# A change to a kernel

A Trainium2 kernel in Tile for eight cores. Each change is traced through the code before it is run; then its result is given, and at the end why.

## The inputs

From the reference program:

~~~python
kernel_name = 'mk_seq_postln_d2_jaxref_r4_6b682e'
~~~

The reference program's inputs, by name, type and shape, before any split over the cores:

~~~text
L0_attn_x: bfloat16 [8, 1024, 256]
L0_attn_qkv_weight: bfloat16 [768, 256]
L0_attn_proj_weight: bfloat16 [256, 256]
L0_attn_proj_bias: bfloat16 [256]
L0_ffn_router_w: bfloat16 [8, 256]
L0_ffn_router_b: bfloat16 [8]
L0_ffn_experts_inter: bfloat16 [7, 256, 1024]
L0_ffn_experts_out: bfloat16 [7, 1024, 256]
L1_attn_W_q: bfloat16 [256, 256]
L1_attn_W_k: bfloat16 [256, 256]
L1_attn_W_v: bfloat16 [256, 256]
L1_attn_b_q: bfloat16 [256]
L1_attn_b_k: bfloat16 [256]
L1_attn_b_v: bfloat16 [256]
L1_ffn_gate: bfloat16 [8, 256]
L1_ffn_corr_bias: bfloat16 [8]
L1_ffn_w1: bfloat16 [8, 128, 128]
L1_ffn_w2: bfloat16 [8, 128, 128]
L1_ffn_fc1_w: bfloat16 [128, 256]
L1_ffn_fc2_w: bfloat16 [256, 128]
L1_ffn_up_w: bfloat16 [1024, 256]
L1_ffn_down_w: bfloat16 [256, 1024]
~~~

## The kernel

This version passes the check below.

~~~python
from contextlib import ExitStack
import numpy as np
import ml_dtypes
import concourse.bass as bass
from concourse import mybir
from concourse.kernels.custom_comms.mesh import tile_mesh_allgather_device, tile_mesh_alltoall_device
from concourse.replica_groups import get_cc_xor_peer_info
GROUPS = [list(range(8))]
F = mybir.ActivationFunctionType
A = mybir.AluOpType
X = mybir.AxisListType.X
F32, BF, F16 = mybir.dt.float32, mybir.dt.bfloat16, mybir.dt.float16
U32 = mybir.dt.uint32
E = mybir.EngineType
CH = ((0, 1), (1, 1), (2, 2), (4, 2), (6, 1), (7, 1))
S = 160
NS = 7 * S
NK = (NS + 127) // 128
CAP = 1024.0
def input_shard_spec():
    return {}
def _consts():
    eye = np.eye(128)
    tri = np.triu(np.ones((128, 128)), 1)
    ones = np.ones((128, 128))
    blk = np.kron(np.eye(16), np.ones((8, 8)))
    blk16 = np.kron(np.eye(16), np.ones((8, 1)))
    iota = np.tile(np.arange(S)[None, :], (128, 1))
    slot = np.full((128, NK), -5.0)
    for k in range(NK):
        for p in range(128):
            s = k * 128 + p
            if s < NS:
                slot[p, k] = s % S
    i8 = np.tile(np.arange(8)[None, :], (128, 1))
    c16 = np.concatenate([eye, tri, ones, iota], 1).astype(np.float16)
    cb = np.concatenate([eye, ones], 1).astype(ml_dtypes.bfloat16)
    c32 = np.concatenate([blk, blk16, slot, i8, np.full((128, 1), 1e-5), np.full((128, 1), 1e-15 / 1024), np.ones((128, 1))], 1).astype(np.float32)
    lt = (np.arange(8)[None, :] < np.arange(8)[:, None]).astype(np.float32)
    return c16, cb, c32, lt
def kernel(tc, ins, outs):
    nc = tc.nc
    c16n, cbn, c32n, ltn = _consts()
    c16d, cbd, c32d, ltd = (nc.inline_tensor(a, name=n) for a, n in ((c16n, "k16"), (cbn, "kbf"), (c32n, "k32"), (ltn, "klt")))
    out = outs[0]
    with (
        tc.sbuf_pool(name="sb", bufs=1) as sb,
        tc.sbuf_pool(name="wk", bufs=2) as wk,
        ExitStack() as late,
        tc.tile_pool(name="dr", bufs=1, space=bass.MemoryType.DRAM) as dr,
        tc.manual_schedule(engines={E.SP}),
        ExitStack() as man,
    ):
        moe, att, psA = ExitStack(), ExitStack(), ExitStack()
        mp = moe.enter_context(tc.sbuf_pool(name="mp", bufs=1))
        x1p = moe.enter_context(tc.sbuf_pool(name="x1p", bufs=1))
        ap = att.enter_context(tc.sbuf_pool(name="ap", bufs=1))
        ps = [psA.enter_context(tc.psum_pool(name="psA", bufs=1))]
        nmm = [8]
        def mm512():
            return ps[0].tile([128, 512], F32, name="mm", bufs=nmm[0])
        def tr16(dt):
            return mm512()[:].bitcast(dt)
        cnt = [0]
        def ev(eng, o, i, func=F.Copy):
            if eng == "a":
                nc.scalar.activation(o, i, func)
            elif func == F.Relu:
                nc.vector.tensor_scalar(o, i, 0.0, None, op0=A.max)
            else:
                nc.vector.tensor_copy(o, i)
        def evac(o, i, func=F.Copy):
            cnt[0] += 1
            ev("a" if cnt[0] % 2 else "v", o, i, func)
        c16 = sb.tile([128, c16n.shape[1]], F16, name="c16")
        cb = sb.tile([128, cbn.shape[1]], BF, name="cb")
        c32 = sb.tile([128, c32n.shape[1]], F32, name="c32")
        lt = sb.tile([128, 8], F32, name="lt")
        eye16, tri16, ones16, iota16 = (c16[:, a:b] for a, b in ((0, 128), (128, 256), (256, 384), (384, 384 + S)))
        eyeb, onesb = cb[:, 0:128], cb[:, 128:256]
        blk, blk16, slotc, i8c = (c32[:, a:b] for a, b in ((0, 128), (128, 144), (144, 144 + NK), (144 + NK, 152 + NK)))
        epsc = c32[:, 152 + NK : 153 + NK]
        epsd = c32[:, 153 + NK : 154 + NK]
        onec = c32[:, 154 + NK : 155 + NK]
        x = ins["L0_attn_x"]
        qkvw = ap.tile([128, 6, 256], BF, name="qkvw")
        qsrc = ins["L0_attn_qkv_weight"].rearrange("(a p) c -> p a c", p=128)
        nc.scalar.dma_start(out=qkvw[:, 2:6], in_=qsrc[:, 2:6])
        nc.sync.dma_start(out=cb[:], in_=cbd[:, :])
        nc.scalar.preload_act_table_set("natural_log_exp_and_others")
        pid = nc.sync.partition_id()
        xb = ap.tile([128, 8, 256], BF, name="xb")
        xsrc = x[bass.ds(pid, 1)].rearrange("o (p t) c -> p (o t) c", t=8)
        for h in range(2):
            nc.sync.dma_start(out=xb[:, 4 * h : 4 * h + 4], in_=xsrc[:, 4 * h : 4 * h + 4])
        xi = sb.tile([128, 8, 256], BF, name="xi")
        xis = x.rearrange("b (j r) c -> j r b c", r=8)[:, bass.ds(pid, 1)].rearrange("j o b c -> j (o b) c")
        nc.scalar.dma_start(out=qkvw[:, 0:2], in_=qsrc[:, 0:2])
        for h in range(2):
            nc.sync.dma_start(out=xi[:, 4 * h : 4 * h + 4], in_=xis[:, 4 * h : 4 * h + 4])
        nc.sync.dma_start(out=c32[:], in_=c32d[:, :])
        nc.sync.dma_start(out=c16[:], in_=c16d[:, :])
        nc.sync.dma_start(out=lt[:], in_=ltd[bass.ds(pid, 1), :].to_broadcast([128, 8]))
        def load(name, shape, src, pool=None):
            t = (pool or sb).tile(shape, BF, name=name)
            nc.sync.dma_start(out=t[:], in_=src[:] if not isinstance(src, bass.AP) else src)
            return t
        projw = load("projw", [128, 2, 256], ins["L0_attn_proj_weight"].rearrange("(a p) c -> p a c", p=128))
        pb = load("pb", [1, 256], ins["L0_attn_proj_bias"].rearrange("(o c) -> o c", o=1))
        rw = load("rw", [8, 256], ins["L0_ffn_router_w"])
        rb = load("rb", [1, 8], ins["L0_ffn_router_b"].rearrange("(o c) -> o c", o=1))
        wi, wo = [], []
        def load_expert(e):
            wi.append(load(f"wi{e}", [128, 2, 1024], ins["L0_ffn_experts_inter"][e].rearrange("(a p) i -> p a i", p=128), mp))
            wo.append(load(f"wo{e}", [128, 8, 256], ins["L0_ffn_experts_out"][e].rearrange("(a p) c -> p a c", p=128), mp))
        load_expert(0)
        def transposes(dst3, blocks, ident, dt, eng=None):
            P = blocks[0].shape[0]
            t = tr16(dt)
            v = t[:, 0 : len(blocks) * P].rearrange("p (n q) -> p n q", q=P)
            for n, b in enumerate(blocks):
                nc.tensor.transpose(v[:, n, :], b, ident)
            (evac if eng is None else (lambda o, i: ev(eng, o, i)))(dst3, v)
        wqkvT = ap.tile([128, 2, 6, 128], BF, name="wqkvT")
        xbT = ap.tile([128, 2, 8, 128], BF, name="xbT")
        xiT = ap.tile([128, 2, 8, 128], BF, name="xiT")
        for c in range(2):
            transposes(wqkvT[:, c, 2:6], [qkvw[:, a, c * 128 : c * 128 + 128] for a in range(2, 6)], eyeb, BF)
        kk = ap.tile([128, 8, 256], BF, name="kk")
        vv = ap.tile([128, 8, 2, 130], BF, name="vv")
        nc.gpsimd.memset(vv[:, :, :, 128:130], 1.0)
        for h in range(2):
            for c in range(2):
                transposes(xbT[:, c, 4 * h : 4 * h + 4], [xb[:, t, c * 128 : c * 128 + 128] for t in range(4 * h, 4 * h + 4)], eyeb, BF)
        vkp = [mm512() for i in range(2)]
        def vk_acc(t):
            for i in range(2):
                nc.tensor.matmul(vkp[i][:, 0:129], lhsT=kk[:, t, i * 128 : i * 128 + 128], rhs=vv[:, t, i, 0:129], start=(t == 0), stop=(t == 7))
        for t in range(8):
            p = mm512()
            for c in range(2):
                nc.tensor.matmul(p[:], lhsT=xbT[:, c, t], rhs=wqkvT[:, c, 2:6].rearrange("p a q -> p (a q)"), start=(c == 0), stop=(c == 1))
            ev("av"[t % 2], kk[:, t], p[:, 0:256], F.Relu)
            ev("av"[t % 2], vv[:, t, :, 0:128], p[:, 256:512].rearrange("p (i q) -> p i q", i=2), F.Relu)
            if t > 1:
                vk_acc(t - 2)
        vk_acc(6)
        vk_acc(7)
        pay = ap.tile([128, 2, 9], F32, name="pay")
        for i in range(2):
            vm = wk.tile([128, 128], F32, name="vm")
            nc.vector.scalar_tensor_tensor(vm[:], vkp[i][:, 0:128], 1.0 / 1024, blk, op0=A.mult, op1=A.mult)
            nc.vector.reduce_sum(pay[:, i, 0:8], vm[:].rearrange("p (h e) -> p e h", e=8), axis=X)
            nc.vector.tensor_scalar(pay[:, i, 8:9], vkp[i][:, 128:129], 1.0 / 1024, None, op0=A.mult)
        vka = ap.tile([128, 16, 9], F32, name="vka")
        tile_mesh_allgather_device(tc, vka[:].rearrange("p (r i) f -> p r (i f)", r=8), pay[:].rearrange("p i f -> p (i f)"), "R p f -> S p R f", replica_groups=GROUPS)
        hold = sb.tile([1, 8], F32, name="hold")
        nc.sync.dma_start(out=hold[:], in_=vka[0:1, 0, 0:8])
        wq = load("wq", [128, 2, 256], ins["L1_attn_W_q"].rearrange("(a p) c -> p a c", p=128))
        wk_ = load("wk_", [128, 2, 256], ins["L1_attn_W_k"].rearrange("(a p) c -> p a c", p=128))
        wv = load("wv", [128, 2, 256], ins["L1_attn_W_v"].rearrange("(a p) c -> p a c", p=128))
        bq = load("bq", [128, 2], ins["L1_attn_b_q"].rearrange("(a p) -> p a", p=128))
        gate = load("gate", [8, 256], ins["L1_ffn_gate"])
        up = load("up", [128, 8, 256], ins["L1_ffn_up_w"].rearrange("(a p) c -> p a c", p=128))
        fc1 = load("fc1", [128, 256], ins["L1_ffn_fc1_w"])
        fc2 = load("fc2", [128, 2, 128], ins["L1_ffn_fc2_w"].rearrange("(a p) l -> p a l", p=128))
        w1 = load("w1", [128, 8, 128], ins["L1_ffn_w1"].rearrange("e i l -> i e l"))
        load_expert(1)
        w2 = load("w2", [128, 8, 128], ins["L1_ffn_w2"].rearrange("e l i -> l e i"))
        down = load("down", [128, 2, 1024], ins["L1_ffn_down_w"].rearrange("(a p) s -> p a s", p=128))
        for e in range(2, 4):
            load_expert(e)
        bv = load("bv", [128, 256], ins["L1_attn_b_v"].rearrange("(o c) -> o c", o=1).to_broadcast([128, 256]))
        cbias = load("cbias", [128, 8], ins["L1_ffn_corr_bias"].rearrange("(o c) -> o c", o=1).to_broadcast([128, 8]))
        for c in range(2):
            transposes(wqkvT[:, c, 0:2], [qkvw[:, a, c * 128 : c * 128 + 128] for a in range(2)], eyeb, BF)
        qT = ap.tile([128, 2, 8, 128], BF, name="qT")
        for h in range(2):
            for c in range(2):
                transposes(xiT[:, c, 4 * h : 4 * h + 4], [xi[:, t, c * 128 : c * 128 + 128] for t in range(4 * h, 4 * h + 4)], eyeb, BF, "a")
        for h in range(2):
            for i in range(2):
                p = mm512()
                for c in range(2):
                    nc.tensor.matmul(p[:], lhsT=wqkvT[:, c, i], rhs=xiT[:, c, 4 * h : 4 * h + 4].rearrange("p a q -> p (a q)"), start=(c == 0), stop=(c == 1))
                ev("a", qT[:, i, 4 * h : 4 * h + 4].rearrange("p a q -> p (a q)"), p[:], F.Relu)
        projT = sb.tile([128, 2, 2, 128], BF, name="projT")
        for c in range(2):
            transposes(projT[:, c], [projw[:, a, c * 128 : c * 128 + 128] for a in range(2)], eyeb, BF, "a")
        rwT = sb.tile([128, 2, 8], BF, name="rwT")
        transposes(rwT[:], [rw[:, c * 128 : c * 128 + 128] for c in range(2)], eyeb[0:8, 0:8], BF, "a")
        vkx = ap.tile([128, 16, 144], F16, name="vkx")
        blk_h = blk16.unsqueeze(1).to_broadcast([128, 16, 16])
        nc.gpsimd.tensor_tensor(vkx[:, :, 128:144], blk_h, vka[:, :, 8:9].to_broadcast([128, 16, 16]), op=A.mult)
        for h in range(4):
            r = slice(4 * h, 4 * h + 4)
            nc.vector.tensor_tensor(
                vkx[:, r, 0:128].rearrange("p r (h e) -> p r h e", e=8),
                vka[:, r, 0:8].unsqueeze(2).to_broadcast([128, 4, 16, 8]),
                blk16.unsqueeze(1).unsqueeze(3).to_broadcast([128, 4, 16, 8]),
                op=A.mult,
            )
        def ln_stats(src, mv):
            st = wk.tile([128, 6], F32, name="st", bufs=4)
            nc.vector.bn_stats(st[:], src)
            nc.vector.bn_aggr(mv, st[:])
        def ln_rstd(mv, n):
            l = wk.tile([128, 8], F32, name="lnl", bufs=4)
            nc.scalar.activation(l[:, 0:n], mv[:, :, 1], F.Ln, bias=epsc)
            nc.scalar.activation(mv[:, :, 1], l[:, 0:n], F.Exp, scale=-0.5)
        def ln_mul(mv):
            nc.vector.scalar_tensor_tensor(mv[:, :, 0], mv[:, :, 0], -1.0, mv[:, :, 1], op0=A.mult, op1=A.mult)
        def ln_fin(mv, n, mid=None):
            ln_rstd(mv, n)
            if mid is not None:
                mid()
            ln_mul(mv)
        def ln_apply(eng, dst, src, mv):
            if eng == "a":
                nc.scalar.activation(dst, src, F.Identity, bias=mv[:, 0:1], scale=mv[:, 1:2])
            else:
                nc.vector.tensor_scalar(dst, src, mv[:, 1:2], mv[:, 0:1], op0=A.mult, op1=A.add)
        pi = ap.tile([128, 8, 256], F16, name="pi")
        rec = ap.tile([128, 8, 32], F32, name="rec")
        lnd = ap.tile([128, 8, 32], F32, name="lnd")
        x1 = sb.tile([128, 8, 256], F16, name="x1")
        piT = ap.tile([128, 2, 8, 128], F16, name="piT")
        mv1 = sb.tile([128, 8, 2], F32, name="mv1")
        x1T = x1p.tile([128, 2, 8, 128], F16, name="x1T")
        lg = sb.tile([128, 8, 8], F32, name="lg")
        v8 = sb.tile([128, 8, 8], F32, name="v8")
        ix8 = sb.tile([128, 8, 8], U32, name="ix8")
        pps = {}
        def l0_a(g):
            ps_ = []
            for b in (2 * g, 2 * g + 1):
                p = mm512()
                for i in range(2):
                    nc.tensor.matmul(p[:, i * 144 : i * 144 + 144], lhsT=qT[:, i, b], rhs=vkx[:, 2 * b + i], start=True, stop=True)
                ps_.append((b, p[:, 0:288].rearrange("p (i n) -> p i n", i=2)))
            for b, pv in ps_:
                nc.scalar.activation(lnd[:, b].rearrange("p (i n) -> p i n", i=2), pv[:, :, 128:144], F.Ln, bias=epsd)
            nc.scalar.activation(rec[:, 2 * g : 2 * g + 2], lnd[:, 2 * g : 2 * g + 2], F.Exp, scale=-1.0)
            for b, pv in ps_:
                nc.vector.tensor_tensor(
                    pi[:, b].rearrange("p (i h e) -> p i h e", i=2, e=8),
                    pv[:, :, 0:128].rearrange("p i (h e) -> p i h e", e=8),
                    rec[:, b].rearrange("p (i h) -> p i h", i=2).unsqueeze(3).to_broadcast([128, 2, 16, 8]),
                    op=A.mult,
                )
        def pair_T(dst, src, g, eng):
            t = tr16(F16)
            v = t[:, 0:512].rearrange("p (c b q) -> p c b q", c=2, b=2)
            for b in range(2):
                for c in range(2):
                    nc.tensor.transpose(v[:, c, b], src[:, 2 * g + b, c * 128 : c * 128 + 128], eye16)
            ev(eng, dst[:, :, 2 * g : 2 * g + 2], v)
        def l0_c(g):
            pps[g] = []
            for b in (2 * g, 2 * g + 1):
                p = mm512()
                for c in range(2):
                    nc.tensor.matmul(p[:, 0:256], lhsT=piT[:, c, b], rhs=projT[:, c].rearrange("p a q -> p (a q)"), start=(c == 0), stop=False)
                nc.tensor.matmul(p[:, 0:256], lhsT=onesb[0:1, :], rhs=pb[:], start=False, stop=False)
                nc.tensor.matmul(p[:, 0:256], lhsT=eyeb, rhs=xi[:, b], start=False, stop=True)
                pps[g].append((b, p))
            sts = [wk.tile([128, 6], F32, name="st", bufs=4) for k in range(2)]
            for st, (b, p) in zip(sts, pps[g]):
                nc.vector.bn_stats(st[:], p[:, 0:256])
            for st, (b, p) in zip(sts, pps[g]):
                nc.vector.bn_aggr(mv1[:, b], st[:])
            ln_rstd(mv1[:, 2 * g : 2 * g + 2], 2)
        def l0_d(g):
            ln_mul(mv1[:, 2 * g : 2 * g + 2])
            for b, p in pps[g]:
                ln_apply("a", x1[:, b], p[:, 0:256], mv1[:, b])
        def l0_f(g):
            p = mm512()
            for k in range(2):
                b = 2 * g + k
                for c in range(2):
                    nc.tensor.matmul(p[:, k * 8 : k * 8 + 8], lhsT=x1T[:, c, b], rhs=rwT[:, c], start=(c == 0), stop=False)
                nc.tensor.matmul(p[:, k * 8 : k * 8 + 8], lhsT=onesb[0:1, :], rhs=rb[:], start=False, stop=True)
            nc.vector.tensor_copy(lg[:, 2 * g : 2 * g + 2].rearrange("p a b -> p (a b)"), p[:, 0:16])
            for b in (2 * g, 2 * g + 1):
                nc.vector.max(v8[:, b], lg[:, b])
            for b in (2 * g, 2 * g + 1):
                nc.vector.max_index(ix8[:, b], v8[:, b], lg[:, b])
        man.enter_context(tc.manual_schedule(engines={E.PE, E.Activation, E.DVE}))
        wqT = sb.tile([128, 2, 2, 128], BF, name="wqT")
        wkT = sb.tile([128, 2, 2, 128], BF, name="wkT")
        def prep_qk():
            for c in range(2):
                transposes(wqT[:, c], [wq[:, a, c * 128 : c * 128 + 128] for a in range(2)], eyeb, BF, "a")
                transposes(wkT[:, c], [wk_[:, a, c * 128 : c * 128 + 128] for a in range(2)], eyeb, BF, "a")
        M = sb.tile([128, 2, 256], F16, name="M")
        u = sb.tile([128, 2], F32, name="u")
        def prep_M():
            for a in range(2):
                p = mm512()
                for c in range(2):
                    nc.tensor.matmul(p[:, 0:256], lhsT=wqT[:, c, a], rhs=wkT[:, c].rearrange("p a q -> p (a q)"), start=(c == 0), stop=(c == 1))
                nc.scalar.activation(M[:, a], p[:, 0:256], F.Copy, scale=1.0 / 16)
                p = mm512()
                for c in range(2):
                    nc.tensor.matmul(p[:, 0:1], lhsT=wkT[:, c, a], rhs=bq[:, c : c + 1], start=(c == 0), stop=(c == 1))
                nc.scalar.activation(u[:, a : a + 1], p[:, 0:1], F.Copy, scale=1.0 / 16)
        gateT = sb.tile([128, 2, 8], BF, name="gateT")
        w1T = sb.tile([128, 8, 128], BF, name="w1T")
        w2T = sb.tile([128, 8, 128], BF, name="w2T")
        fc1T = sb.tile([128, 2, 128], BF, name="fc1T")
        fc2T = sb.tile([128, 2, 128], BF, name="fc2T")
        upT = sb.tile([128, 2, 8, 128], BF, name="upT")
        downT = sb.tile([128, 8, 2, 128], BF, name="downT")
        fills = [
            prep_qk,
            lambda: transposes(gateT[:], [gate[:, c * 128 : c * 128 + 128] for c in range(2)], eyeb[0:8, 0:8], BF, "a"),
            lambda: transposes(fc1T[:], [fc1[:, c * 128 : c * 128 + 128] for c in range(2)], eyeb, BF, "a"),
            lambda: transposes(fc2T[:], [fc2[:, a] for a in range(2)], eyeb, BF, "a"),
            lambda: transposes(upT[:, 0], [up[:, a, 0:128] for a in range(8)], eyeb, BF, "a"),
            lambda: transposes(upT[:, 1], [up[:, a, 128:256] for a in range(8)], eyeb, BF, "a"),
            lambda: transposes(w1T[:], [w1[:, e] for e in range(8)], eyeb, BF, "a"),
            lambda: transposes(w2T[:], [w2[:, e] for e in range(8)], eyeb, BF, "a"),
            lambda: transposes(downT[:, 0:4].rearrange("p k a q -> p (k a) q"), [down[:, a, k * 128 : k * 128 + 128] for k in range(4) for a in range(2)], eyeb, BF, "a"),
            lambda: transposes(downT[:, 4:8].rearrange("p k a q -> p (k a) q"), [down[:, a, k * 128 : k * 128 + 128] for k in range(4, 8) for a in range(2)], eyeb, BF, "a"),
        ]
        def fill(n=1):
            for f in fills[:n]:
                f()
            del fills[:n]
        stages = dict(
            A=l0_a,
            B=lambda g: pair_T(piT, pi, g, "a"),
            C=l0_c,
            D=l0_d,
            E=lambda g: pair_T(x1T, x1, g, "v"),
            F=l0_f,
            W=lambda g: fill(),
        )
        for step in "A0 A1 A2 B0 A3 B1 C0 B2 C1 D0 B3 C2 E0 D1 C3 F0 E1 D2 F1 E2 D3 F2 E3 F3".split():
            stages[step[0]](int(step[1]))
        att.close()
        gp = moe.enter_context(tc.sbuf_pool(name="gp", bufs=1, reuse_waits="tile"))
        B88 = [128, 8, 8]
        sh = sb.tile(B88, F32, name="sh")
        nc.vector.tensor_tensor(sh[:], lg[:], v8[:, :, 0:1].to_broadcast(B88), op=A.subtract)
        ex = sb.tile(B88, F32, name="ex")
        nc.scalar.activation(ex[:], sh[:], F.Exp)
        fill(6)
        i8b = i8c.unsqueeze(1).to_broadcast(B88)
        m0 = sb.tile(B88, F32, name="m0")
        nc.vector.tensor_tensor(m0[:], i8b, ix8[:, :, 0:1].to_broadcast(B88), op=A.is_equal)
        m1 = sb.tile(B88, F32, name="m1")
        nc.vector.tensor_tensor(m1[:], i8b, ix8[:, :, 1:2].to_broadcast(B88), op=A.is_equal)
        nc.vector.tensor_tensor(m0[:], m0[:], m1[:], op=A.add)
        nc.vector.tensor_tensor(m0[:], m0[:], ex[:], op=A.mult)
        mk = sb.tile(B88, F16, name="mk")
        nc.vector.tensor_scalar(mk[:], m0[:], 0.0, None, op0=A.is_gt)
        sm = sb.tile([128, 8], F32, name="sm")
        nc.vector.reduce_sum(sm[:], ex[:], axis=X)
        rs = sb.tile([128, 8], F32, name="rs")
        nc.vector.reciprocal(rs[:], sm[:])
        ws = sb.tile(B88, F32, name="ws")
        nc.vector.tensor_tensor(ws[:], m0[:], rs[:].unsqueeze(2).to_broadcast(B88), op=A.mult)
        mka = sb.tile([128, 8, 64], F16, name="mka")
        tile_mesh_allgather_device(tc, mka[:], mk[:].rearrange("p a b -> p (a b)"), "R p f -> S p R f", replica_groups=GROUPS)
        nc.sync.dma_start(out=hold[:], in_=mka[0:1, 0, 0:16].bitcast(F32))
        for e in range(4, 7):
            load_expert(e)
        def prefix(p, m3, extra):
            nc.tensor.matmul(p[:, 0:64], lhsT=tri16, rhs=m3.rearrange("p a b -> p (a b)"), start=True, stop=False)
            for b in range(7):
                nc.tensor.matmul(
                    p[:, 8 * (b + 1) : 64], lhsT=ones16, rhs=m3[:, b : b + 1].to_broadcast([128, 7 - b, 8]), start=False, stop=(b == 6 and extra is None)
                )
            if extra is not None:
                nc.tensor.matmul(p[:, 0:64], lhsT=eye16, rhs=extra.rearrange("p a b -> p (a b)"), start=False, stop=True)
        lrp = mm512()
        prefix(lrp, mk[:], None)
        lr = sb.tile(B88, F32, name="lr")
        lrp3 = lrp[:, 0:64].rearrange("p (a b) -> p a b", b=8)
        nc.vector.scalar_tensor_tensor(lr[:], lrp3, 1.0, mk[:], op0=A.add, op1=A.mult)
        nc.vector.tensor_scalar(lr[:], lr[:], -1.0, None, op0=A.add)
        nw = sb.tile([128, 8], F32, name="nw")
        G = gp.tile([128, 8, NS], F16, name="G")
        xgT = gp.tile([128, 2, NS], F16, name="xgT")
        def build_G(e):
            for b in range(8):
                nc.vector.tensor_scalar(
                    G[:, b, e * S : e * S + S], iota16, lr[:, b, e : e + 1], ws[:, b, e : e + 1], op0=A.is_equal, op1=A.mult
                )
        def gather(e):
            p = mm512()
            for c in range(2):
                for b in range(8):
                    nc.tensor.matmul(p[:, c * S : c * S + S], lhsT=x1[:, b, c * 128 : c * 128 + 128], rhs=G[:, b, e * S : e * S + S], start=(b == 0), stop=(b == 7))
            ev("a", xgT[:, :, e * S : e * S + S], p[:, 0 : 2 * S].rearrange("p (c s) -> p c s", c=2))
        x1n = gp.tile([128, 8, 256], F16, name="x1n")
        wov = sb.tile([128, 8, 7], F32, name="wov")
        lrk = sb.tile(B88, F16, name="lrk")
        ovm = sb.tile([128, 8, 7], F16, name="ovm")
        ovi = sb.tile([1, 8], mybir.dt.int32, name="ovi")
        def r2(b):
            return G[:, b, 512:1024].bitcast(F32)
        def extra(e):
            for h in range(2):
                for i in range(8):
                    p = mm512()
                    for c in range(2):
                        nc.tensor.matmul(p[:], lhsT=wi[e][:, c, i * 128 : i * 128 + 128], rhs=x1T[:, c, 4 * h : 4 * h + 4].rearrange("p a q -> p (a q)"), start=(c == 0), stop=(c == 1))
                    ev("v", G[:, i, 0:512], p[:], F.Relu)
                for b in range(4 * h, 4 * h + 4):
                    p = mm512()
                    for i in range(8):
                        q = b % 4 * 128
                        nc.tensor.matmul(p[:, 0:256], lhsT=G[:, i, q : q + 128], rhs=wo[e][:, i], start=(i == 0), stop=(i == 7))
                    nc.vector.scalar_tensor_tensor(r2(b), p[:, 0:256], wov[:, b, e : e + 1], r2(b), op0=A.mult, op1=A.add)
        msum = sb.tile(B88, F16, name="msum")
        msl = sb.tile(B88, F16, name="msl")
        mkl = sb.tile([128, 8, 64], F16, name="mkl")
        def positions():
            nc.vector.tensor_tensor(mkl[:], mka[:], lt[:].unsqueeze(2).to_broadcast([128, 8, 64]), op=A.mult)
            with nc.allow_low_precision("counts up to 8 are exact"):
                nc.vector.reduce_sum(msum[:].rearrange("p a b -> p (a b)"), mka[:].rearrange("p r f -> p f r"), axis=X)
                nc.vector.reduce_sum(msl[:].rearrange("p a b -> p (a b)"), mkl[:].rearrange("p r f -> p f r"), axis=X)
        def positions_b():
            posp = mm512()
            prefix(posp, msum[:], msl[:])
            kp = sb.tile(B88, F32, name="kp")
            nc.vector.scalar_tensor_tensor(kp[:], posp[:, 0:64].rearrange("p (a b) -> p a b", b=8), CAP, mk[:], op0=A.is_lt, op1=A.mult)
            nc.vector.scalar_tensor_tensor(kp[:], lr[:], 1.0, kp[:], op0=A.add, op1=A.mult)
            nc.vector.tensor_scalar(lrk[:], kp[:], -1.0, None, op0=A.add)
            nc.vector.tensor_scalar(nw[:], ws[:, :, 7], 1.0, None, op0=A.add)
            for b in range(8):
                nc.gpsimd.tensor_scalar(x1n[:, b], x1[:, b], nw[:, b : b + 1], None, op0=A.mult)
            nc.vector.scalar_tensor_tensor(wov[:], lrk[:, :, 0:7], float(S), ws[:, :, 0:7], op0=A.is_ge, op1=A.mult)
            nc.vector.tensor_scalar(ovm[:], wov[:], 0.0, None, op0=A.is_gt)
        def positions_c():
            tp = tr16(F16)
            nc.tensor.transpose(tp[0:64, 0:128], lrk[:].rearrange("p a b -> p (a b)"), eye16)
            lrT = sb.tile([64, 128], F16, name="lrT")
            nc.vector.tensor_copy(lrT[:], tp[0:64, 0:128])
            lrd = dr.tile([8, 8, 128], F16, name="lrd")
            nc.sync.dma_start(out=lrd[:].rearrange("e b j -> b e j"), in_=lrT[:])
            nc.gpsimd.memset(GT[:, NK - 1], -1.0)
            for e in range(7):
                s = e * S
                while s < e * S + S:
                    k, p0 = divmod(s, 128)
                    n = min(128 - p0, e * S + S - s)
                    nc.sync.dma_start(out=GT[p0 : p0 + n, k], in_=lrd[e].rearrange("b j -> (b j)").unsqueeze(0).to_broadcast([n, 1024]))
                    s += n
        def overflow():
            op_ = mm512()
            nc.tensor.matmul(op_[0:1, 0:56], lhsT=ones16[:, 0:1], rhs=ovm[:].rearrange("p a b -> p (a b)"), start=True, stop=True)
            ove = sb.tile([1, 8], F32, name="ove")
            nc.vector.reduce_sum(ove[:, 0:7], op_[0:1, 0:56].rearrange("p (a b) -> p b a", b=7), axis=X)
            nc.vector.reduce_sum(ove[:, 7:8], ove[:, 0:7], axis=X)
            nc.vector.tensor_scalar(ove[:], ove[:], 1.0, None, op0=A.min)
            nc.vector.tensor_copy(ovi[:], ove[:])
        GT = gp.tile([128, NK, 1024], F16, name="GT")
        oT = gp.tile([128, 2, NK * 128], F16, name="oT")
        nc.gpsimd.memset(oT[:, :, NS:], 0.0)
        og = gp.tile([128, NK, 2, 128], F16, name="og")
        hTs = {}
        def exp_up(e):
            hT = wk.tile([128, 8, S], F16, name="hT", bufs=3)
            for n_, g in enumerate(((0, 1, 2), (3, 4, 5), (6, 7))):
                p = mm512()
                for n, i in enumerate(g):
                    for c in range(2):
                        nc.tensor.matmul(p[:, n * S : n * S + S], lhsT=wi[e][:, c, i * 128 : i * 128 + 128], rhs=xgT[:, c, e * S : e * S + S], start=(c == 0), stop=(c == 1))
                ev("a", hT[:, g[0] : g[-1] + 1].rearrange("p a s -> p (a s)"), p[:, 0 : len(g) * S], F.Relu)
            hTs[e] = hT
        def exp_down(e):
            p = mm512()
            for c in range(2):
                for i in range(8):
                    nc.tensor.matmul(p[:, c * S : c * S + S], lhsT=wo[e][:, i, c * 128 : c * 128 + 128], rhs=hTs[e][:, i], start=(i == 0), stop=(i == 7))
            ev("a", oT[:, :, e * S : e * S + S], p[:, 0 : 2 * S].rearrange("p (c s) -> p c s", c=2))
        def ogt(k0, k1):
            transposes(og[:, k0:k1].rearrange("p k c q -> p (k c) q"), [oT[:, c, k * 128 : k * 128 + 128] for k in range(k0, k1) for c in range(2)], eye16, F16)
        build_G(0)
        gather(0)
        build_G(1)
        fill(1)
        prep_M()
        gather(1)
        busy = (E.PE, E.DVE)
        exp_up(0)
        for e in range(1, 7):
            if e + 1 < 7:
                build_G(e + 1)
                gather(e + 1)
            if e == 1:
                positions()
            if e == 2:
                positions_b()
            if e == 3:
                positions_c()
            if e == 4:
                overflow()
            exp_up(e)
            exp_down(e - 1)
            if e >= 5:
                for k in (3 * e - 15, 3 * e - 14, 3 * e - 13):
                    nc.vector.tensor_scalar(GT[:, k], GT[:, k], slotc[:, k : k + 1], None, op0=A.is_equal)
            if e == 5:
                ogt(0, 4)
        exp_down(6)
        for k in range(6, NK):
            nc.vector.tensor_scalar(GT[:, k], GT[:, k], slotc[:, k : k + 1], None, op0=A.is_equal)
        ogt(4, 7)
        ogt(7, 9)
        x2 = sb.tile([128, 8, 256], F16, name="x2")
        mv2 = sb.tile([128, 8, 2], F32, name="mv2")
        pend = None
        for b in range(8):
            p = mm512()
            for k in range(NK):
                nc.tensor.matmul(p[:, 0:256], lhsT=GT[:, k, b * 128 : b * 128 + 128], rhs=og[:, k].rearrange("p c q -> p (c q)"), start=(k == 0), stop=(k == NK - 1))
            nc.vector.tensor_tensor(r2(b), x1n[:, b], p[:, 0:256], op=A.add)
            ln_stats(r2(b), mv2[:, b])
            if pend is not None:
                ln_mul(mv2[:, pend : pend + 2])
                for k in (pend, pend + 1):
                    ln_apply("a", x2[:, k], r2(k), mv2[:, k])
                pend = None
            if b % 2:
                ln_rstd(mv2[:, b - 1 : b + 1], 2)
                pend = b - 1
        ln_mul(mv2[:, 6:8])
        for k in (6, 7):
            ln_apply("a", x2[:, k], r2(k), mv2[:, k])
        fill(3)
        over = nc.values_load(ovi[0:1, 7:8], engines=busy, min_val=0, max_val=1)
        for arm in tc.Switch({g: over for g in busy}, n=2):
            if arm:
                for e in range(7):
                    one = nc.values_load(ovi[0:1, e : e + 1], engines=busy, min_val=0, max_val=1)
                    for inner in tc.Switch({g: one for g in busy}, n=2):
                        if inner:
                            extra(e)
                for b in range(8):
                    ln_stats(r2(b), mv2[:, b])
                nc.vector.tensor_scalar(mv2[:, :, 1], mv2[:, :, 1], 1e-5, -0.5, op0=A.add, op1=A.pow)
                for b in range(8):
                    nc.vector.tensor_scalar(x2[:, b], r2(b), mv2[:, b, 0:1], mv2[:, b, 1:2], op0=A.subtract, op1=A.mult)
        xa = sb.tile([128, 8, 256], F16, name="xa")
        tile_mesh_alltoall_device(tc, xa[:], x2[:], replica_groups=GROUPS)
        moe.close()
        psA.close()
        fp = late.enter_context(tc.sbuf_pool(name="fp", bufs=1, reuse_waits="tile"))
        psB = late
        ps[0] = psB.enter_context(tc.psum_pool(name="psB", bufs=1, reuse_waits="tile"))
        every = [fp.tile([128, 7, n, 256], BF, name=f"every{g}") for g, (t0, n) in enumerate(CH)]
        nmm[0] = 4
        xaT = fp.tile([128, 2, 8, 128], F16, name="xaT")
        for h in range(2):
            for c in range(2):
                transposes(xaT[:, c, 4 * h : 4 * h + 4], [xa[:, t, c * 128 : c * 128 + 128] for t in range(4 * h, 4 * h + 4)], eye16, F16, "av"[c])
        def half(t3, c, h):
            return t3[:, c, 4 * h : 4 * h + 4].rearrange("p a q -> p (a q)")
        def big():
            return ps[0].tile([128, 1024], F32, name="S", bufs=2)
        gT = fp.tile([128, 2, 8, 128], F16, name="gT")
        def make_g(h):
            for a in range(2):
                p = mm512()
                for c in range(2):
                    nc.tensor.matmul(p[:], lhsT=M[:, c, a * 128 : a * 128 + 128], rhs=half(xaT, c, h), start=(c == 0), stop=(c == 1))
                if a:
                    nc.vector.tensor_scalar(half(gT, a, h), p[:], u[:, a : a + 1], None, op0=A.add)
                else:
                    nc.scalar.activation(half(gT, a, h), p[:], F.Identity, bias=u[:, a : a + 1])
        xav = fp.tile([128, 8, 256], F32, name="xav")
        for t in range(8):
            nc.gpsimd.tensor_tensor(xav[:, t], xa[:, t], bv[:], op=A.add)
        V = fp.tile([128, 8, 256], F16, name="V")
        x3 = fp.tile([128, 8, 256], F16, name="x3")
        x3T = fp.tile([128, 2, 8, 128], F16, name="x3T")
        mv3 = sb.tile([128, 8, 2], F32, name="mv3")
        st3 = {}
        def att_S(t):
            p = big()
            for h in range(2):
                for c in range(2):
                    nc.tensor.matmul(p[:, h * 512 : h * 512 + 512], lhsT=gT[:, c, t], rhs=half(xaT, c, h), start=(c == 0), stop=(c == 1))
            mx = wk.tile([128, 1], F32, name="mx", bufs=4)
            st3[t] = (p, mx)
        def att_M(t):
            p, mx = st3[t]
            nc.vector.reduce_max(mx[:], p[:], axis=X, negate=True)
        def att_E(t):
            p, mx = st3[t]
            P = fp.tile([128, 8, 128], F16, name="P", bufs=3)
            rsum = wk.tile([128, 1], F32, name="rsum", bufs=4)
            nc.scalar.activation(P[:].rearrange("p a q -> p (a q)"), p[:], F.Exp, bias=mx[:], accum_out=rsum[:])
            st3[t] = [P, rsum]
        def att_T(t):
            tt = tr16(F16)
            v = tt.rearrange("p (n q) -> p n q", q=128)
            for k in range(8):
                nc.tensor.transpose(v[:, k], st3[t][0][:, k], eye16)
            st3[t].append(v)
        def att_P(t):
            PT = fp.tile([128, 8, 128], F16, name="PT", bufs=2)
            ev("a", PT[:], st3[t][2])
            st3[t] = [PT, st3[t][1]]
        def att_V(t):
            PT, rsum = st3[t]
            rinv = wk.tile([128, 1], F32, name="rinv", bufs=4)
            nc.vector.reciprocal(rinv[:], rsum[:])
            p = mm512()
            for k in range(8):
                nc.tensor.matmul(p[:, 0:256], lhsT=PT[:, k], rhs=V[:, k], start=(k == 0), stop=(k == 7))
            r = wk.tile([128, 256], F32, name="r", bufs=4)
            nc.vector.scalar_tensor_tensor(r[:], p[:, 0:256], rinv[:], xav[:, t], op0=A.mult, op1=A.add)
            st3[t] = r
        def att_B(t):
            st = wk.tile([128, 6], F32, name="st", bufs=4)
            nc.vector.bn_stats(st[:], st3[t][:])
            return st
        def att_A(t):
            nc.vector.bn_aggr(mv3[:, t], att_B(t)[:])
        def att_L(t):
            l = wk.tile([128, 1], F32, name="l3", bufs=4)
            nc.scalar.activation(l[:], mv3[:, t, 1:2], F.Ln, bias=epsc)
            nc.scalar.activation(l[:], l[:], F.Exp, scale=-0.5)
            nc.gpsimd.tensor_scalar(x3[:, t], st3[t][:], mv3[:, t, 0:1], l[:], op0=A.subtract, op1=A.mult)
        def att_X(t):
            transposes(x3T[:, :, t], [x3[:, t, c * 128 : c * 128 + 128] for c in range(2)], eye16, F16, "v")
        def make_V(t):
            p = mm512()
            for k in range(2):
                for c in range(2):
                    nc.tensor.matmul(p[:, k * 256 : k * 256 + 256], lhsT=xaT[:, c, t + k], rhs=wv[:, c], start=(c == 0), stop=(c == 1))
            ev("a", V[:, t : t + 2].rearrange("p a q -> p (a q)"), p[:])
        wdB = [fp.tile([128, 8, 512], F16, name=f"wdB{h}") for h in range(2)]
        def gate_steps(h):
            B4 = [128, 4, 8]
            V_ = nc.vector
            def tile_(n, shape, dt=F32):
                return wk.tile(shape, dt, name=n, bufs=2)
            p = mm512()
            for t in range(4):
                for c in range(2):
                    nc.tensor.matmul(p[:, t * 8 : t * 8 + 8], lhsT=x3T[:, c, 4 * h + t], rhs=gateT[:, c], start=(c == 0), stop=(c == 1))
            e1 = tile_("e1", [128, 32])
            e2 = tile_("e2", [128, 32])
            nc.scalar.activation(e2[:], p[:, 0:32], F.Abs)
            nc.scalar.activation(e1[:], p[:, 0:32], F.Relu, scale=-1.0)
            nc.scalar.activation(e2[:], e2[:], F.Exp, scale=-1.0)
            nc.scalar.activation(e2[:], e2[:], F.Ln, bias=onec)
            yield
            V_.tensor_tensor(e1[:], e1[:], e2[:], op=A.add)
            sc = tile_("sc", B4)
            nc.scalar.activation(sc[:].rearrange("p a b -> p (a b)"), e1[:], F.Exp, scale=-1.0)
            yield
            sf = tile_("sf", B4)
            V_.tensor_tensor(sf[:], sc[:], cbias[:].unsqueeze(1).to_broadcast(B4), op=A.add)
            sg = sf[:].rearrange("p a (g k) -> p (a g) k", k=4)
            hi = tile_("hi", [128, 8, 2])
            lo = tile_("lo", [128, 8, 2])
            V_.tensor_tensor(hi[:], sg[:, :, 0:2], sg[:, :, 2:4], op=A.max)
            V_.tensor_tensor(lo[:], sg[:, :, 0:2], sg[:, :, 2:4], op=A.add)
            t1 = tile_("t1", [128, 8])
            t2 = tile_("t2", [128, 8])
            V_.tensor_tensor(t1[:], hi[:, :, 0], hi[:, :, 1], op=A.add)
            V_.tensor_tensor(t2[:], lo[:, :, 0], lo[:, :, 1], op=A.max)
            V_.tensor_tensor(t1[:], t1[:], t2[:], op=A.max)
            yield
            gs = t1[:].rearrange("p (a g) -> p a g", g=2)
            gm = tile_("gm", [128, 4, 2])
            V_.tensor_tensor(gm[:, :, 0], gs[:, :, 0], gs[:, :, 1], op=A.is_ge)
            V_.tensor_tensor(gm[:, :, 1], gs[:, :, 0], gs[:, :, 1], op=A.is_lt)
            V_.tensor_tensor(sg, sg, gm[:].rearrange("p a g -> p (a g)").unsqueeze(2).to_broadcast([128, 8, 4]), op=A.mult)
            v8b = tile_("v8b", B4)
            ix8b = tile_("ix8b", B4, U32)
            for t in range(4):
                V_.max(v8b[:, t], sf[:, t])
            yield
            for t in range(4):
                V_.max_index(ix8b[:, t], v8b[:, t], sf[:, t])
            yield
            i8b4 = i8c.unsqueeze(1).to_broadcast(B4)
            g0 = tile_("g0", B4)
            g1 = tile_("g1", B4)
            V_.tensor_tensor(g0[:], i8b4, ix8b[:, :, 0:1].to_broadcast(B4), op=A.is_equal)
            V_.tensor_tensor(g1[:], i8b4, ix8b[:, :, 1:2].to_broadcast(B4), op=A.is_equal)
            V_.tensor_tensor(g0[:], g0[:], g1[:], op=A.add)
            V_.tensor_tensor(g0[:], g0[:], sc[:], op=A.mult)
            yield
            gsum = tile_("gsum", [128, 4])
            V_.reduce_sum(gsum[:], g0[:], axis=X)
            V_.tensor_scalar(gsum[:], gsum[:], 1e-20, None, op0=A.add)
            V_.reciprocal(gsum[:], gsum[:])
            wd = tile_("wd", B4, F16)
            V_.tensor_tensor(wd[:], g0[:], gsum[:].unsqueeze(2).to_broadcast(B4), op=A.mult)
            yield
            tp = tr16(F16)
            nc.tensor.transpose(tp[0:32, 0:128], wd[:].rearrange("p a b -> p (a b)"), eye16)
            wdT = wk.tile([32, 128], F16, name="wdT")
            V_.tensor_copy(wdT[:], tp[0:32, 0:128])
            wdd = dr.tile([8, 4, 128], F16, name=f"wdd{h}")
            nc.sync.dma_start(out=wdd[:].rearrange("e b j -> b e j"), in_=wdT[:])
            nc.sync.dma_start(out=wdB[h][:], in_=wdd[:].rearrange("e b j -> e (b j)").unsqueeze(0).to_broadcast([128, 8, 512]))
            yield
        hs = fp.tile([128, 8, 1024], BF, name="hs")
        latT = sb.tile([128, 1024], F16, name="latT")
        cT = sb.tile([128, 1024], BF, name="cT")
        y = fp.tile([128, 8, 256], BF, name="y")
        mv4 = sb.tile([128, 8, 2], F32, name="mv4")
        acc, ras = [None, None], [None, None]
        def lat(h):
            p = mm512()
            for c in range(2):
                nc.tensor.matmul(p[:], lhsT=fc1T[:, c], rhs=half(x3T, c, h), start=(c == 0), stop=(c == 1))
            ev("a", latT[:, h * 512 : h * 512 + 512], p[:])
        def square(o, i, n):
            if n == 2:
                nc.gpsimd.tensor_tensor(o[:, 0], i[:, 0], i[:, 0], op=A.mult)
                nc.vector.tensor_tensor(o[:, 1], i[:, 1], i[:, 1], op=A.mult)
            else:
                nc.vector.tensor_tensor(o, i, i, op=A.mult)
        def U(h, s0, n=2):
            p = big() if n == 2 else mm512()
            for k in range(n):
                for c in range(2):
                    nc.tensor.matmul(p[:, k * 512 : k * 512 + 512], lhsT=upT[:, c, s0 + k], rhs=half(x3T, c, h), start=(c == 0), stop=(c == 1))
            hv = hs[:, s0 : s0 + n, h * 512 : h * 512 + 512]
            nc.scalar.activation(hv, p[:].rearrange("p (n q) -> p n q", q=512), F.Relu)
        def SU(h, s0, n=2):
            hv = hs[:, s0 : s0 + n, h * 512 : h * 512 + 512]
            square(hv, hv, n)
        def D(h, t):
            if t == 0:
                acc[h] = [None, None]
            if t % 2 == 0:
                acc[h][t // 2] = mm512()[:].rearrange("p (a q) -> p a q", q=256)
            for s in range(8):
                q = (4 * h + t) * 128
                nc.tensor.matmul(acc[h][t // 2][:, t % 2], lhsT=hs[:, s, q : q + 128], rhs=downT[:, s].rearrange("p a q -> p (a q)"), start=(s == 0 and t % 2 == 0), stop=False, skip_group_check=True)
        def R(h, e0, n=2):
            if e0 == 0:
                ras[h] = (fp.tile([128, 8, 512], BF, name="ra", bufs=1), fp.tile([128, 8, 512], BF, name=f"rq{h}"))
            ra, rq = ras[h]
            p = big() if n == 2 else mm512()
            for k in range(n):
                nc.tensor.matmul(p[:, k * 512 : k * 512 + 512], lhsT=w1T[:, e0 + k], rhs=latT[:, h * 512 : h * 512 + 512], start=True, stop=True)
            nc.scalar.activation(ra[:, e0 : e0 + n], p[:].rearrange("p (n q) -> p n q", q=512), F.Relu)
        def SR(h, e0, n=2):
            ra, rq = ras[h]
            nc.vector.tensor_tensor(rq[:, e0 : e0 + n], ra[:, e0 : e0 + n], ra[:, e0 : e0 + n], op=A.mult)
        def routed_w(h, es=(0, 2, 4, 6)):
            rq = ras[h][1]
            for e in es:
                nc.vector.tensor_tensor(rq[:, e : e + 2], rq[:, e : e + 2], wdB[h][:, e : e + 2], op=A.mult)
        def routed_down(h):
            p = big()[:, 0:512]
            for n, e in enumerate(range(8)):
                nc.tensor.matmul(p, lhsT=w2T[:, e], rhs=ras[h][1][:, e], start=(n == 0), stop=(n == 7))
            ev("a", cT[:, h * 512 : h * 512 + 512], p)
        r4 = {}
        def finish(t0, mid=(None, None)):
            h = t0 // 4
            for t in range(t0, t0 + 4):
                nc.tensor.matmul(acc[h][t % 4 // 2][:, t % 2], lhsT=cT[:, t * 128 : t * 128 + 128], rhs=fc2T[:].rearrange("p a q -> p (a q)"), start=False, stop=False, skip_group_check=True)
                nc.tensor.matmul(acc[h][t % 4 // 2][:, t % 2], lhsT=eye16, rhs=x3[:, t], start=False, stop=True, skip_group_check=True)
            for t in range(t0, t0 + 4, 2):
                st = [wk.tile([128, 6], F32, name="st", bufs=4) for k in range(2)]
                for k in range(2):
                    nc.vector.bn_stats(st[k][:], acc[h][t % 4 // 2][:, k])
                for k in range(2):
                    nc.vector.bn_aggr(mv4[:, t + k], st[k][:])
                ln_fin(mv4[:, t : t + 2], 2, mid[t % 4 // 2])
                for k in range(2):
                    ln_apply("a", y[:, t + k], acc[h][t % 4 // 2][:, k], mv4[:, t + k])
        def send(g):
            t0, n = CH[g]
            for arm in tc.SwitchCoreId([E.Pool], n=128):
                r = arm.logical % 8
                if r:
                    to = get_cc_xor_peer_info(arm.logical, r, node_id_4=arm.node_id_4)
                    cc.remote_dma(every[g][:, r - 1], y[:, t0 : t0 + n], remote_sem=cc.sems[g], pid=to.peer_pid, routing_id=to.peer_routing_id, dma_engine_mask=to.peer_dma_mask)
                elif g == 0:
                    cc.wait_entry_barrier(synchronizes=[e[:] for e in every])
        def receive(g):
            for arm in tc.SwitchCoreId([E.Pool], n=128):
                if arm.logical % 8 == 0:
                    inc = sum(bin(get_cc_xor_peer_info(arm.logical + q, q, node_id_4=arm.node_id_4).peer_dma_mask).count("1") for q in range(1, 8))
                    cc.wait_inc(cc.sems[g], inc, acquire=[every[g][:]])
        with (
            tc.manual_schedule(engines={E.Pool}),
            tc.collective(replica_groups=GROUPS, shared_outs=[e[:] for e in every], sems=len(CH)) as cc,
        ):
            make_g(0)
            att_S(0)
            att_M(0)
            for t in range(0, 8):
                st = None
                if 0 <= t - 1 < 8:
                    att_T(t - 1)
                if t < 7:
                    att_S(t + 1)
                if t < 8:
                    att_E(t)
                if t == 1:
                    make_g(1)
                if t < 2:
                    make_V(4 * t)
                    make_V(4 * t + 2)
                if 0 <= t - 2 < 8:
                    att_V(t - 2)
                if 0 <= t - 3 < 8:
                    att_L(t - 3)
                if 0 <= t - 4 < 8:
                    att_X(t - 4)
                if 0 <= t - 2 < 8:
                    st = att_B(t - 2)
                if t < 7:
                    att_M(t + 1)
                if st is not None:
                    nc.vector.bn_aggr(mv3[:, t - 2], st[:])
                if 0 <= t - 1 < 8:
                    att_P(t - 1)
            att_T(7)
            att_V(6)
            att_L(5)
            att_X(4)
            att_A(6)
            att_P(7)
            g0 = gate_steps(0)
            next(g0)
            att_L(6)
            U(0, 0)
            next(g0)
            att_V(7)
            att_A(7)
            att_X(5)
            U(0, 2)
            att_L(7)
            SU(0, 0)
            next(g0)
            U(0, 4)
            att_X(6)
            SU(0, 2)
            next(g0)
            next(g0)
            U(0, 6)
            next(g0)
            lat(0)
            R(0, 0)
            att_X(7)
            g1 = gate_steps(1)
            next(g1)
            next(g0)
            R(0, 2)
            next(g1)
            next(g0)
            lat(1)
            SU(0, 4)
            next(g1)
            R(0, 4)
            next(g1)
            SU(0, 6)
            R(0, 6)
            next(g1)
            SR(0, 0)
            next(g1)
            U(1, 0)
            next(g1)
            SR(0, 2)
            U(1, 2)
            D(0, 0)
            next(g1)
            SR(0, 4)
            SU(1, 0)
            U(1, 4)
            D(0, 1)
            SR(0, 6)
            routed_w(0, (0, 2))
            SU(1, 2)
            U(1, 6)
            D(0, 2)
            routed_w(0, (4, 6))
            SU(1, 4)
            R(1, 0)
            D(0, 3)
            SU(1, 6)
            R(1, 2)
            SR(1, 0)
            R(1, 4)
            routed_down(0)
            SR(1, 2)
            R(1, 6)
            SR(1, 4)
            D(1, 0)
            routed_w(1, (0,))
            SR(1, 6)
            finish(0, (lambda: routed_w(1, (2,)), lambda: routed_w(1, (4,))))
            routed_w(1, (6,))
            for g in range(3):
                send(g)
                receive(g)
            D(1, 1)
            D(1, 2)
            D(1, 3)
            routed_down(1)
            finish(4)
            for g in range(3, len(CH)):
                send(g)
                receive(g)
            for r in tc.Switch({E.SP: pid}, n=8):
                if r == 0:
                    for g, (t0, n) in enumerate(CH):
                        o = out.rearrange("b (j r) c -> j b r c", r=8)[:, :, t0 : t0 + n]
                        nc.sync.dma_start(out=o[:, 0], in_=y[:, t0 : t0 + n])
                        nc.sync.dma_start(out=o[:, 1:8], in_=every[g][:])
~~~

## The check

Each version is built for the chip and then run in the instruction-level simulator with its race detector on. The run must end, and the outputs must be finite and agree with the reference within bounds. A version can fail by a data race, a semaphore race, a deadlock, NaN or inf, wrong values, a read of memory that it has not written, or a refusal by the build. The simulator fills memory that was never written with NaN and refuses most reads of bytes that still belong to an earlier tile. Tile gives a tile its slot at its first write; tiles of one tag take their slots in the order in which the code first writes them, while other ready work may be reordered; a deadlock over slots is found when the kernel is built.

## Change 1, to the kernel above

~~~diff
--- before.py
+++ after.py
@@ -13,7 +13,7 @@
 U32 = mybir.dt.uint32
 E = mybir.EngineType
 CH = ((0, 1), (1, 1), (2, 2), (4, 2), (6, 1), (7, 1))
-S = 160
+S = 148
 NS = 7 * S
 NK = (NS + 127) // 128
 CAP = 1024.0
@@ -543,7 +543,19 @@
                             extra(e)
                 for b in range(8):
                     ln_stats(r2(b), mv2[:, b])
-                nc.vector.tensor_scalar(mv2[:, :, 1], mv2[:, :, 1], 1e-5, -0.5, op0=A.add, op1=A.pow)
+                vv = wk.tile([128, 8], F32, name="nwu", bufs=1)
+                y = wk.tile([128, 8], F32, name="nwy", bufs=1)
+                z = wk.tile([128, 8], F32, name="nwz", bufs=1)
+                I32 = mybir.dt.int32
+                nc.vector.tensor_scalar(vv[:], mv2[:, :, 1], 1e-5, None, op0=A.add)
+                nc.vector.tensor_scalar(z[:].bitcast(I32), vv[:].bitcast(I32), 1, None, op0=A.logical_shift_right)
+                nc.vector.tensor_scalar(y[:].bitcast(I32), z[:].bitcast(I32), -1.0, float(0x5F3759DF), op0=A.mult, op1=A.add)
+                for _ in range(4):
+                    nc.vector.tensor_tensor(z[:], y[:], y[:], op=A.mult)
+                    nc.vector.tensor_tensor(z[:], z[:], vv[:], op=A.mult)
+                    nc.vector.tensor_scalar(z[:], z[:], -0.5, 1.5, op0=A.mult, op1=A.add)
+                    nc.vector.tensor_tensor(y[:], y[:], z[:], op=A.mult)
+                nc.vector.tensor_copy(mv2[:, :, 1], y[:])
                 for b in range(8):
                     nc.vector.tensor_scalar(x2[:, b], r2(b), mv2[:, b, 0:1], mv2[:, b, 1:2], op0=A.subtract, op1=A.mult)
         xa = sb.tile([128, 8, 256], F16, name="xa")
@@ -558,7 +570,7 @@
         xaT = fp.tile([128, 2, 8, 128], F16, name="xaT")
         for h in range(2):
             for c in range(2):
-                transposes(xaT[:, c, 4 * h : 4 * h + 4], [xa[:, t, c * 128 : c * 128 + 128] for t in range(4 * h, 4 * h + 4)], eye16, F16, "av"[c])
+                transposes(xaT[:, c, 4 * h : 4 * h + 4], [xa[:, t, c * 128 : c * 128 + 128] for t in range(4 * h, 4 * h + 4)], eye16, F16, "aa"[c])
         def half(t3, c, h):
             return t3[:, c, 4 * h : 4 * h + 4].rearrange("p a q -> p (a q)")
         def big():
@@ -569,7 +581,7 @@
                 p = mm512()
                 for c in range(2):
                     nc.tensor.matmul(p[:], lhsT=M[:, c, a * 128 : a * 128 + 128], rhs=half(xaT, c, h), start=(c == 0), stop=(c == 1))
-                if a:
+                if a and h:
                     nc.vector.tensor_scalar(half(gT, a, h), p[:], u[:, a : a + 1], None, op0=A.add)
                 else:
                     nc.scalar.activation(half(gT, a, h), p[:], F.Identity, bias=u[:, a : a + 1])
~~~

### Trace

1. Hunks in order.
   - Hunk 1 sets `S = 148`. It reaches `NS`, `NK`, `iota`, `slot`, the widths of `G`, `xgT`, `oT` and `hT`, the PSUM column ranges in `gather`, `exp_up` and `exp_down`, the DMA pieces in `positions_c`, and the overflow threshold.
   - Hunk 2 replaces one DVE `A.pow` in the overflow arm by three `wk` tiles (`nwu`, `nwy`, `nwz`) and a bit trick with four Newton trips. It also rebinds the Python name `vv` and binds `y`, a name that the kernel binds again later.
   - Hunk 3 moves the `xaT` evacuations for `c == 1` from DVE to ACT.
   - Hunk 4 moves `make_g(0)` with `a == 1` from DVE to ACT.

2. Sizes: `NS` = 7·148 = 1036 and `NK` = (1036+127)//128 = 9, the same block count as before (1120 also gave 9). The padded length is 1152. The calls `ogt(0, 4)`, `ogt(4, 7)`, `ogt(7, 9)` and the column split of `c32` therefore stand. `c16` has 384+148 = 532 columns, and `iota16` ends there.

3. Does `r2(b)` still fit? It takes `G[:, b, 512:1024]`, and 1024 ≤ 1036. A row of `G` is 2072 bytes, so the start is b·2072+1024. Both terms divide by 4, so the fp32 view is aligned, as the Trainium skill's SBUF page asks of an operand's start. `extra` writes `G[:, i, 0:512]`, which does not touch `r2`.

4. PSUM widths: `exp_up` writes 3·148 = 444 columns and `gather` and `exp_down` write 296, all under the 512 of a bank. Groups are issued one after the other on disjoint columns. A later `start` clears only status bits and not data, so finished sums remain.

5. Is every row of `GT` written? The pieces from `divmod(s, 128)` are:
   - e=0: (k0, 0, 128), (k1, 0, 20).
   - e=3, s=444: (k3, 60, 68), (k4, 0, 80).
   - e=6, s=888: (k6, 120, 8), (k7, 0, 128), (k8, 0, 12).

   The pieces abut, since each expert starts where the last ended, up to 1036. Rows 12..127 of block 8 come from `nc.gpsimd.memset(GT[:, NK - 1], -1.0)`. There `slotc` is -5, so the comparison gives 0. The overlap of memset and DMA on rows 0..11 is one tile, ordered by Tile.

6. Is `oT` written before `ogt` reads it? `ogt(0, 4)` reads columns 0..511 after `exp_down(4)`, when 5·148 = 740 columns exist. `ogt(4, 9)` follows `exp_down(6)` with 1036 columns, and `memset(oT[:, :, NS:], 0.0)` fills 1036..1151. No byte is left unwritten. `G` is covered whole by `build_G(0..6)`.

7. What of tokens with local rank 148 to 159, formerly in a slot? `iota16` ends at 147, so `build_G` gives them no column, and `slotc` never equals their rank. `wov` uses `float(S)` with `is_ge`, so a kept token with rank ≥ 148 gets its weight there, while a dropped token has `lrk` = -1. `overflow` counts them and `ovi` selects the arm. With CAP 1024 over eight cores, even routing keeps about 128 per expert and core, so overflow may really occur for some core. The arm must then be correct.

8. The arm by hand. For a flagged e, `extra` computes relu(wi·x1T) for 512 tokens into `G[:, i, 0:512]`, then wo, and adds `wov`·result to `r2(b)`. For h=1 it overwrites the same half of `G` after the h=0 matmuls read it; Tile tracks that. `x1T`, `wi` and `wo` live until `moe.close()`. Only PE and DVE appear, matching `busy`. `r2` was filled in the main b loop with the residual plus the slotted part, before `ln_apply` read it. So the sum is complete and each token enters once per expert.

9. Statistics: `ln_stats` rewrites `mv2` with mean and variance, discarding ACT's earlier values. `vv` = var+1e-5. The shift reads and writes int32 views; the raw-bit section of the scalar operands page says logical shifts are exact on the 32-bit lane and an immediate there is a raw pattern, so 1 means a shift by one. Whether the builder encodes the Python integer 1 so is not printed.

10. Magic step: for var near 1 the bits are 1065353216 and z = 532676608. Then y = 1597463007 - 532676608 ≈ 1064786399. The fp32 arithmetic rounds by up to about 128 units, as the Vector engine computes integers in fp32. That is around 1e-5 relative in y, harmless as a seed. The value lies inside int32. The seed's error is about 3.4 percent. Newton squares it with factor 1.5: about 0.2 percent, 5e-6, then fp32 precision, so the fourth trip is spare.

11. Newton order: z=y², z=z·v, z=1.5-0.5z, y=y·z. The operands are exact-overlap in-place or distinct tiles, all in SBUF on DVE. The read-after-write chain on one engine needs semaphores, which Tile places from tile accesses. `tensor_copy(mv2[:, :, 1], y[:])` then feeds `x2` as (r2-mean)·rstd. The next DVE line reads the scalar after that tracked write.

12. Do the rebound names break a closure? `vk_acc` reads `vv`, but its last call `vk_acc(7)` came long before. `y` is rebound by `y = fp.tile([128, 8, 256], BF, name="y")` before `finish` or `send` runs. The new tags `nwu`, `nwy`, `nwz` are unique and written once each in code. Space: they add 96 bytes, while three `hT` buffers alone lose 576, so `wk` shrinks.

13. Hunk 3: `"aa"[c]` is always "a", so `ev` issues an ACT Copy from PSUM to SBUF. Is there a cycle? PE transposes into `mm` slots (four), ACT drains in the same order, and nothing earlier in ACT's queue waits on these. The four tiles fit the four slots in any case.

14. Hunk 4: for h=0 both a go to `F.Identity` with `bias=u[:, a : a + 1]`, an fp32 per-partition column written in `prep_M`, and `u` is in `sb`, still alive. This computes p+u as DVE did. For h=1, a=1 remains DVE. In ACT's order `make_g(0)` precedes `att_E(0)`, and `att_S(0)` needs both halves of `gT`. PE waits on ACT, and ACT waits only on the preceding matmuls, so no loop closes.

15. Weighing: the geometry closes by count and the ACT moves are equivalent. The riskiest new access is the int32 view chain in the overflow arm, closed by the exact shift and the four Newton trips. What remains is the immediate's encoding, and the overflow arm being taken where S=160 rarely would. The forecast is a pass.

Verdict before the run: it passes the check (chance of passing: 84 in 100).

### Result

The version passed the check.

## Why change 1 passed

A near version read memory that it had not written, or went out of bounds:

~~~text
concourse.bass_interp.WorkerFailure: Worker process crashed during simulation: 4 (exit code 1), 7 (exit code 1)
Worker 4 raised RuntimeError: Attempt to read data for sbuf tensor nwu_2623 (id: 147) accessed memory that's uninitialized
(The other workers' errors are in this exception's `raised`, and on stderr.)
~~~

From that version to this one:

~~~diff
--- before.py
+++ after.py
@@ -544,14 +544,14 @@
                 for b in range(8):
                     ln_stats(r2(b), mv2[:, b])
-                u = wk.tile([128, 8], F32, name="nwu", bufs=1)
+                vv = wk.tile([128, 8], F32, name="nwu", bufs=1)
                 y = wk.tile([128, 8], F32, name="nwy", bufs=1)
                 z = wk.tile([128, 8], F32, name="nwz", bufs=1)
                 I32 = mybir.dt.int32
-                nc.vector.tensor_scalar(u[:], mv2[:, :, 1], 1e-5, None, op0=A.add)
-                nc.vector.tensor_scalar(z[:].bitcast(I32), u[:].bitcast(I32), 1, None, op0=A.logical_shift_right)
+                nc.vector.tensor_scalar(vv[:], mv2[:, :, 1], 1e-5, None, op0=A.add)
+                nc.vector.tensor_scalar(z[:].bitcast(I32), vv[:].bitcast(I32), 1, None, op0=A.logical_shift_right)
                 nc.vector.tensor_scalar(y[:].bitcast(I32), z[:].bitcast(I32), -1.0, float(0x5F3759DF), op0=A.mult, op1=A.add)
                 for _ in range(4):
                     nc.vector.tensor_tensor(z[:], y[:], y[:], op=A.mult)
-                    nc.vector.tensor_tensor(z[:], z[:], u[:], op=A.mult)
+                    nc.vector.tensor_tensor(z[:], z[:], vv[:], op=A.mult)
                     nc.vector.tensor_scalar(z[:], z[:], -0.5, 1.5, op0=A.mult, op1=A.add)
                     nc.vector.tensor_tensor(y[:], y[:], z[:], op=A.mult)
@@ -571,5 +571,5 @@
         for h in range(2):
             for c in range(2):
-                transposes(xaT[:, c, 4 * h : 4 * h + 4], [xa[:, t, c * 128 : c * 128 + 128] for t in range(4 * h, 4 * h + 4)], eye16, F16, "av"[c])
+                transposes(xaT[:, c, 4 * h : 4 * h + 4], [xa[:, t, c * 128 : c * 128 + 128] for t in range(4 * h, 4 * h + 4)], eye16, F16, "aa"[c])
         def half(t3, c, h):
             return t3[:, c, 4 * h : 4 * h + 4].rearrange("p a q -> p (a q)")
@@ -582,5 +582,5 @@
                 for c in range(2):
                     nc.tensor.matmul(p[:], lhsT=M[:, c, a * 128 : a * 128 + 128], rhs=half(xaT, c, h), start=(c == 0), stop=(c == 1))
-                if a:
+                if a and h:
                     nc.vector.tensor_scalar(half(gT, a, h), p[:], u[:, a : a + 1], None, op0=A.add)
                 else:
~~~

The easiest place to break is Python name binding. `make_g` is defined in `kernel` and looks `u` up when it is called, after the overflow arm has been built. Its lines read `u[:, a : a + 1]`, meant to be the [128, 2] tile that `prep_M` writes with `scale=1.0 / 16`.

The near version wrote `u = wk.tile([128, 8], F32, name="nwu", bufs=1)` in the arm. A Python `for` arm opens no scope, so every later `make_g` took tile `nwu`. Only the arm writes that tile, and the arm runs only on a core whose `over` is 1. The message, "sbuf tensor nwu_2623 ... uninitialized", fits. It names no reader, but the arm writes `nwu` whole before it reads it, and the only printed lines outside the arm that then read `u` are the two bias reads in `make_g`. So worker 4 skipped the arm and read the tile there; worker 7's error is not printed. On a core that took it, the bias would be variance plus 1e-5: wrong values (not shown).

This version names the tile `vv`. The old `vv` is read last by `vk_acc(7)`, long before. `y` is rebound by `y = fp.tile(...)` before `finish` and `send`, and no other printed line reads `z`. So `u` keeps `prep_M`'s tile. The deciding rule, late lookup of a closure's variable, comes from the code; the message shows the result.

On a chip. No chip run of this version is shown, and a pass in the simulator leaves that open.

The trace in hindsight. Step 12 decided it, asking "Do the rebound names break a closure?" and closing `vv` and `y`; step 14 ties `u` to `prep_M`. Step 15 ranked the int32 chain riskiest, whereas the near version failed on the name.

One false wording, in step 12: the new tags are "written once each in code". Only `nwu` has one write; `nwy` has the seed and the `y*z` line (5 writes over four trips), `nwz` the shift and three loop lines (13). Each is allocated once, so nothing breaks. Step 14 is also loose in "needs both halves of gT": `att_S(0)` reads `gT[:, c, 0]`, which is both `c` of the h=0 half only, and the h=1 half is written by `make_g(1)` after `att_S(0)`. The step's conclusion stands, since `make_g(0)` writes both `a` of that half.

Step 9's doubt about the immediate 1 is not shown settled, since no printed run says that a core took the arm. The pass does settle the build's acceptance of these operands.

To carry over. When an edit adds a local name inside a long kernel function, list every closure called later that reads that name and check which tile it will then find, especially if the new tile is written only inside a conditional arm.
